# A change to a kernel

A Trainium2 kernel in raw Bass. Each change is traced through the code before it is run; then its result is given, and at the end why.

## The inputs

The reference program's inputs, by name, type and shape:

~~~text
x: float32 [4, 1024, 256]
ctx_2048: float32 [4, 64, 512]
L0_attn_w_qkva: float32 [256, 768]
L0_attn_gamma: float32 [256]
L0_xattn_Wq: float32 [256, 1024]
L0_xattn_Wkv: float32 [512, 2048]
L0_xattn_null_kv: float32 [2, 64]
L0_xattn_Wout: float32 [1024, 256]
L0_xattn_ln_scale: float32 [256]
L0_xattn_ln_bias: float32 [256]
L0_ffn_w_gate: float32 [1024, 256]
L0_ffn_w_up: float32 [1024, 256]
L0_ffn_w_down: float32 [256, 1024]
~~~

## The kernel

This version passes the check below. Parts that the changes do not touch are left out, as marked.

~~~python
from contextlib import ExitStack
import concourse.bass as bass
from concourse import mybir
F32 = mybir.dt.float32
F32R = mybir.dt.float32r
BF16 = mybir.dt.bfloat16
I16 = mybir.dt.int16
ALU = mybir.AluOpType
ACT = mybir.ActivationFunctionType
AX = mybir.AxisListType
P = 128
MAGIC = 12582912.0
QMAX = 127.0
CLIP = 1e-5
def decoder_layer(nc, x, ctx_in, w_qkva, gamma, Wq, Wkv, null_kv, Wout, ln_scale, ln_bias,
                  w_gate, w_up, w_down, out):
    B, N, D = x.shape
    MK, CTX = ctx_in.shape[1:]
    INNER = Wq.shape[1]
    DH = null_kv.shape[1]
    H = INNER // DH
# ... lines 22 to 24 left out
    KD = D // P
    GT = 4
    GN = GT * P
    NG = T // GT
    HC = INNER // P
    J = MK + 1
    HB = H // 2
    CC = CTX // P
    FC = FI // P
    BM = B * MK
    assert (KD, GT, DH, MK, H, N // GN) == (2, 4, 64, 64, 16, 2) and BM == 256 and HB * MK == 512
    x_t = x.rearrange("b n d -> (b n) d").rearrange("(t p) d -> p t d", p=P)
    out_t = out.rearrange("b n d -> (b n) d").rearrange("(t p) d -> p t d", p=P)
    with ExitStack() as stack:
# ... lines 39 to 45 left out
        def banks(b, n):
            return psum[:, b:b + n, :]
        xs = sbuf("xs", [P, T, D])
# ... lines 49 to 58 left out
        expo = sbuf("expo", [P, 2 * GT])
        wscale = sbuf("wscale", [P, 4])
        rstd2 = sbuf("rstd2", [P, T])
# ... lines 62 to 74 left out
        ve2 = sbuf("ve2", [P, GT])
# ... lines 76 to 93 left out
        with ExitStack() as early:
            region_w = early.enter_context(nc.sbuf_tensor("region_w", [P, KD * B * H * MK], F32))
            region_a = early.enter_context(nc.sbuf_tensor("region_a", [P, GT * D + 4 * KD * GN], F32))
            w1hi = early.enter_context(nc.sbuf_tensor("w1hi", [P, KD, 3 * D], F32R))
            w1lo = early.enter_context(nc.sbuf_tensor("w1lo", [P, KD, 3 * D], F32R))
            xT1hi = early.enter_context(nc.sbuf_tensor("xT1hi", [P, 2, KD, GN], F32R))
            xT1lo = early.enter_context(nc.sbuf_tensor("xT1lo", [P, 2, KD, GN], F32R))
            region_b = early.enter_context(nc.sbuf_tensor("region_b", [P, 2048 + 9216], F32))
# ... lines 102 to 106 left out
        region_d = sbuf("region_d", [P, 9216])
# ... lines 108 to 115 left out
        a = carve(region_a, [("xn", GD), ("hid", 2 * KD * GN), ("y", 2 * KD * GN)])
# ... lines 117 to 123 left out
        f = carve(region_b, [("wq", KD * INNER), ("wout", HC * D), ("ctx", 2 * CTX),
                             ("wv", CC * INNER), ("ctxT", CC * BM),
                             ("kvT", 4 * BM)])
        wq_raw = f["wq"].rearrange("p (k n) -> p k n", k=KD)
        wout = f["wout"].rearrange("p (c n) -> p c n", c=HC)
        ctx_raw = f["ctx"].rearrange("p (r n) -> p r n", r=2)
        wv = f["wv"].rearrange("p (k n) -> p k n", k=CC)
        ctxT = f["ctxT"].rearrange("p (k n) -> p k n", k=CC)
        xT1hi_flat = xT1hi[:, :, :, :].rearrange("p r k n -> p (r k n)")
        xT1lo_flat = xT1lo[:, :, :, :].rearrange("p r k n -> p (r k n)")
        ctxThi = xT1hi_flat[:, 0:CC * BM].rearrange("p (k n) -> p k n", k=CC)
        kvwhi = xT1hi_flat[:, CC * BM:].rearrange("p (r k n) -> p r k n", r=2, k=CC)
        kvwlo = xT1lo_flat[:, 0:CC * BM].rearrange("p (r k n) -> p r k n", r=2, k=CC)
# ... lines 137 to 145 stand in the diff
        def slot_of(h):
            return h - h % 4 + 2 * (h % 2) + (h % 4) // 2
        vw_flat = VW[:, :, :, :].rearrange("p b c n -> p (b c n)")
        wk = vw_flat[:, 0:CC * INNER].rearrange("p (k n) -> p k n", k=CC)
        wqT = vw_flat[:, CC * INNER:CC * INNER + HC * D].rearrange("p (c n) -> p c n", c=HC)
        xn1 = [a["xn"].rearrange("p (t d) -> p t d", t=GT),
               vw_flat[:, B * HC * D - GD:].rearrange("p (t d) -> p t d", t=GT)]
        WN = FI * D // P
        raw = [region_w[:, i * WN:(i + 1) * WN] for i in range(3)]
        at = 3 * WN
        tern = [region_w[:, at:at + WN // 2].bitcast(BF16), region_w[:, at + WN // 2:at + WN].bitcast(BF16),
                vw_flat[:, CC * INNER + HC * D:CC * INNER + HC * D + WN // 2].bitcast(BF16)]
        s = carve(region_d, [("y", 2 * D), ("z", 2 * D), ("nT", 2 * D // 2), ("nh", FI // 2), ("free", D),
                             ("xn", 4 * D), ("e", 2 * H * J), ("nhT", FI // 2), ("gap", 480),
                             ("p", 2 * H * MK), ("pT", HC * P)])
        xn2 = s["xn"].rearrange("p (r d) -> p r d", r=4)
# ... lines 162 to 168 left out
        nh_end = s["xn"][:, 0:FI // 2].bitcast(BF16)
        nhT3 = [r["nhT"].bitcast(BF16).rearrange("p (k n) -> p k n", k=FC) for r in (s, c)]
        nq3 = c["nq"].bitcast(I16)
# ... lines 172 to 177 left out
        wout_loaded = sem("wout_loaded")
        ctx_loaded = sem("ctx_loaded")
        wk_loaded = sem("wk_loaded")
        wv_loaded = sem("wv_loaded")
# ... lines 182 to 208 left out
        y_merged = sem("y_merged")
        x1_done = sem("x1_done")
        st2_done = sem("st2_done")
        mv2_done = sem("mv2_done")
        ve2_done = sem("ve2_done")
        rstd2_done = sem("rstd2_done")
        nmr2_done = sem("nmr2_done")
# ... lines 216 to 221 left out
        wqT_psum = sem("wqT_psum")
        wqT0_ready = sem("wqT0_ready")
        wqT1_ready = sem("wqT1_ready")
        nulls_negated = sem("nulls_negated")
# ... lines 226 to 245 left out
        tern_ready = sem("tern_ready")
        wT_ready = [sem(f"wT_ready{i}") for i in range(3)]
        xn2_ready = sem("xn2_ready")
# ... lines 249 to 304 left out
        def positive(value):
            return not isinstance(value, int) or value > 0
        def registers(eng, *values):
            return [value if isinstance(value, int) else eng.to_reg(value) for value in values]
        def exists(n, count):
            return not isinstance(n, int) or 0 <= n < count
        def upto(n, count):
            return min(n, count) if isinstance(n, int) else n
        def filling(n):
            return isinstance(n, int) and 0 <= n < 5
        late_pairs = VW[:, :, HC // 2:, :].rearrange("p b c n -> p b (c n)")
        wsum = VW[:, B - 1, HC - 1, :]
        def e_of(t):
            return late_pairs[:, 2 * t:2 * t + 2, 0:HB * J] if t < 2 else \
                e2[:, t % 2, :].rearrange("p (r n) -> p r n", r=2)
        def p_of(t):
            return p2[:, 1 - t % 2, :]
        def score_bank(t):
            return 6 if t < 2 else 0
        def gate_bank(n):
            return 4 if n < T - 2 else 0
        def nh_of(t):
# ... lines 327 to 334 stand in the diff
            return n >> 1
        def batch(n):
            b = n >> (TB.bit_length() - 1)
            return b if isinstance(b, int) else b.with_bounds(min_val=0, max_val=B - 1)
        def groups(step):
            for g in range(-2, NG + 2):
                step(g, g % 2)
        def steps(step):
            for n in range(T):
                step(n, n % 4)
        block = stack.enter_context(nc.Block())
        @block.sync
        def _(sp):
            def load_by_columns(i, w):
                for k in range(w.shape[1] // P):
                    at = k * w.shape[0]
                    sp.dma_start(raw[i][:, at:at + w.shape[0]].rearrange("p (o c) -> p o c", c=P),
                                 w[:, k * P:(k + 1) * P].rearrange("(o p) c -> p o c", p=P)).then_inc(ffn_loaded[i], 16)
            def weight_T(i, wT):
                sp.wait_ge(tern_ready, i + 1)
                sp.dma_start_transpose(wT[:, :, :].rearrange("p k (o c) -> p (k o) c", c=P), tern[i]).then_inc(wT_ready[i], 16)
            sp.dma_start(xs[:, GT * 0:GT * 1, :], x_t[:, GT * 0:GT * 1, :]).then_inc(x_loaded[0], 16)
            sp.dma_start(w1, w_qkva.rearrange("(k p) n -> p k n", p=P)) \
                .then_inc(w1_loaded, 16)
            sp.dma_start(gcol[:, :], gamma.rearrange("(k p) -> p k", p=P),
                 allow_slow_non_contiguous=True) \
                .then_inc(gcol_loaded, 16)
            sp.dma_start(xs[:, GT * 1:GT * 2, :], x_t[:, GT * 1:GT * 2, :]).then_inc(x_loaded[1], 16)
            sp.dma_start(xs[:, GT * 2:GT * 3, :], x_t[:, GT * 2:GT * 3, :]).then_inc(x_loaded[2], 16)
            load_by_columns(0, w_gate)
            load_by_columns(1, w_up)
            sp.dma_start(xs[:, GT * 3:, :], x_t[:, GT * 3:, :]).then_inc(x_loaded[3], 16)
            load_by_columns(2, w_down)
            sp.dma_start(ctx_raw, ctx_in.rearrange("b m c -> (b m) c").rearrange("(r p) c -> p r c", p=P)) \
                .then_inc(ctx_loaded, 16)
            sp.dma_start(wq_raw, Wq.rearrange("(k p) n -> p k n", p=P)) \
                .then_inc(wq_loaded, 16)
            sp.dma_start(wk, Wkv[:, 0:INNER].rearrange("(k p) n -> p k n", p=P)) \
                .then_inc(wk_loaded, 16)
            for i in range(2):
                sp.dma_start(nulls[0:DH, i:i + 1], null_kv[i].rearrange("(d o) -> d o", o=1)) \
# ... lines 376 to 385 stand in the diff
                .then_inc(ln_loaded, 16)
            def transpose_y(g):
                for plane in range(2):
                    sp.wait_ge(y_split, 2 * (g - WHOLE_Y) + plane + 1)
                    if g > WHOLE_Y:
                        sp.wait_ge(y_merged, 2 * (g - WHOLE_Y))
                    sp.dma_start_transpose(y_planes_T[:, plane, :, :], y_planes[:, plane, :]) \
                        .then_inc(y_plane_T[plane], 16)
            for g in range(WHOLE_Y, NG - 1):
                transpose_y(g)
            weight_T(0, wgT)
# ... lines 397 to 404 stand in the diff
                    sp.wait_ge(down_psum, t - 1)
                sp.dma_start_transpose(nhT3[t % 2], nh_of(t)).then_inc(nhT_ready[t % 2], 16)
            def transpose_z(t):
                sp.wait_ge(n3_ready, t + 1)
                if t > 1:
                    sp.wait_ge(up_psum, t - 1)
                sp.dma_start_transpose(nT3[:, t % 2, :, :], n3[:, t % 2, :]).then_inc(nT_ready[t % 2], 16)
            def store(t):
                sp.wait_ge(x3_done, t + 1)
                sp.dma_start(out_t[:, t, :], xs[:, t, :]).then_inc(stored, 16)
            def stages2_3(n, u4):
                if n == T - 1:
                    transpose_z(n - 3)
# ... lines 418 to 440 left out
            sp.wait_ge(stored, 16 * T)
        @block.gpsimd
        def _(pool):
            pool.memset(expo[:, 0:GT], -0.5).then_inc(consts_set, 1)
            pool.memset(expo[:, GT:2 * GT], 0.5).then_inc(consts_set, 1)
# ... lines 446 to 453 left out
            pool.memset(nvsel[:, :], 0.0).then_inc(nvsel_zero, 1)
            pool.wait_ge(consts_set, 2)
            def rounded(i):
                pool.wait_ge(wrecip_done, 1)
                pool.tensor_scalar(raw[i], raw[i], wrecip[:, (2, 3, 0)[i]:(2, 3, 0)[i] + 1], MAGIC, ALU.mult, ALU.add) \
                    .then_inc(magic_added, 1)
                pool.wait_ge(magic_added, i + 1)
                pool.tensor_scalar(raw[i], raw[i], 1.0, -MAGIC, ALU.mult, ALU.add).then_inc(round_done, 1)
            def split_context():
                pool.wait_ge(q_psum, NG)
                pool.wait_ge(ctxT_ready, 1)
                pool.tensor_copy(ctxThi, ctxT).then_inc(ctxT_hi_ready, 1)
                pool.wait_ge(ctxT_hi_ready, 1)
# ... lines 467 to 489 stand in the diff
                    pool.tensor_tensor(rows, rows, yTs, ALU.add).then_inc(x1_done, 1)
# ... lines 491 to 500 stand in the diff
                        .then_inc(nulls_negated, 1)
                    rounded(0)
                    rounded(1)
                if isinstance(g, int) and g == NG - 1:
                    rounded(2)
            groups(stage1)
            split_kvw(WHOLE)
# ... lines 508 to 513 stand in the diff
            pool.wait_ge(wout_loaded, 16)
            pool.tensor_tensor(wsum, wout[:, 0, :], wout[:, 1, :], ALU.add).then_inc(wout_summed, 1)
            for pair in range(2, HC):
                pool.wait_ge(wout_summed, pair - 1)
                pool.tensor_tensor(wsum, wsum, wout[:, pair, :], ALU.add).then_inc(wout_summed, 1)
            split_kvw(HC + 5)
            def add_output(t):
                v = t % 2
                pool.wait_ge(y2_ready, t + 1)
                pool.tensor_tensor(y2[:, v, :], y2[:, v, :], ls_bc[:, :], ALU.mult).then_inc(y2_scaled, 1)
                pool.wait_ge(y2_scaled, t + 1)
                pool.tensor_tensor(y2[:, v, :], y2[:, v, :], lb_bc[:, :], ALU.add).then_inc(y2_biased, 1)
                pool.wait_ge(y2_biased, t + 1)
                pool.tensor_tensor(xs[:, t, :], xs[:, t, :], y2[:, v, :], ALU.add).then_inc(x2_done, 1)
            def probabilities(t):
# ... lines 529 to 532 left out
                if t < 2:
                    if t == 1:
                        pool.wait_ge(kvw_ready, 2 * HC - WHOLE)
                    for hh in range(2):
                        heads = slice(hh * HB, (hh + 1) * HB)
                        pool.tensor_tensor(p_of(t).rearrange("p (h j) -> p h j", j=MK)[:, heads, :],
                                           e_of(t)[:, hh, :].rearrange("p (h j) -> p h j", j=J)[:, :, 0:MK],
                                           rden[:, v, heads].unsqueeze(2).broadcast_to([P, HB, MK]), ALU.mult) \
                            .then_inc(*((p_ready, 1) if hh == 1 else (p_first, 1)))
                else:
                    e = e2[:, v, :].rearrange("p (h j) -> p h j", j=J)
                    pool.tensor_tensor(p_of(t).rearrange("p (h j) -> p h j", j=MK), e[:, :, 0:MK],
                                       rden[:, v, :].unsqueeze(2).broadcast_to([P, H, MK]), ALU.mult) \
# ... lines 546 to 555 left out
            def deviation4(t):
# ... lines 557 to 560 left out
                pool.tensor_scalar(sc4[:, u, 0:1], mv4[:, u, 1:2], 1e-5, None, ALU.add).then_inc(ve4_done, 1)
                pool.wait_ge(ve4_done, t + 1)
                pool.tensor_tensor(sc4[:, u, 1:2], sc4[:, u, 0:1], expo[:, 0:1], ALU.pow).then_inc(rstd4_done, 1)
                pool.wait_ge(rstd4_done, t + 1)
                pool.tensor_scalar(sc4[:, u, 2:3], mv4[:, u, 0:1], sc4[:, u, 1:2], -1.0, ALU.mult, ALU.mult) \
                    .then_inc(nmr4_done, 1)
            def deviation3(t):
                u = t % 2
                pool.wait_ge(mv3_done, t + 1)
                pool.tensor_scalar(sc3[:, u, 0:1], mv3[:, u, 1:2], 1e-6, None, ALU.add).then_inc(ve3_done, 1)
                pool.wait_ge(ve3_done, t + 1)
                pool.tensor_tensor(sc3[:, u, 1:2], sc3[:, u, 0:1], expo[:, 0:1], ALU.pow).then_inc(rstd3_done, 1)
                pool.wait_ge(rstd3_done, t + 1)
                pool.tensor_scalar(sc3[:, u, 2:3], mv3[:, u, 0:1], sc3[:, u, 1:2], -1.0, ALU.mult, ALU.mult) \
                    .then_inc(nmr3_done, 1)
            def quantise_z(t):
                v = t % 2
                pool.wait_ge(qr_done, t + 1)
                pool.tensor_scalar(z3[:, v, :], z3[:, v, :], qr[:, v, 1:2], MAGIC, ALU.mult, ALU.add) \
# ... lines 580 to 583 left out
                pool.tensor_scalar(n3[:, v, :], z3[:, v, :], 1.0, -MAGIC, ALU.mult, ALU.add).then_inc(n3_ready, 1)
# ... lines 585 to 607 left out
            deviation4(T - 2)
            quantise_z(T - 3)
            deviation3(T - 1)
            cast_h(T - 6)
            add_output(T - 1)
            quantise_z(T - 2)
            deviation4(T - 1)
            cast_h(T - 5)
            quantise_z(T - 1)
            for t in range(T - 4, T - 1):
                cast_h(t)
        @block.scalar
        def _(act):
            act.preload_act_table(ACT.Sigmoid)
# ... lines 622 to 633 stand in the diff
                    act.wait_ge(y1_done, g)
                    for plane in range(2):
                        if g - 1 > WHOLE_Y:
                            act.wait_ge(y_plane_T[plane], 16 * (g - 1 - WHOLE_Y))
                        act.activation(y_planes[:, plane, :], y_plane(v, plane), ACT.Copy).then_inc(y_split, 1)
                if exists(g - 1, WHOLE_Y):
                    act.wait_ge(yT_psum, g)
                    if positive(g - 1):
                        act.wait_ge(x1_done, g - 1)
                    act.activation(yTs, banks(6, 2).rearrange("p b (t d) -> p (b t) d", d=D), ACT.Copy) \
                        .then_inc(yT_copied, 1)
                if exists(g, NG):
                    act.wait_ge(a_psum, g + 1)
                    if positive(2 * g):
# ... lines 648 to 650 left out
                    act.activation(hid[:, u, :, :], banks(2, 2), ACT.Sigmoid).then_inc(sig_ready, 1)
                if exists(g + 1, NG):
# ... lines 653 to 655 left out
                    act.activation(xT1hi[:, v, :, :], banks(0, 2), ACT.Copy).then_inc(xT1_hi, 1)
                if exists(g + 2, NG):
# ... lines 658 to 660 left out
                    for t in range(GT):
                        act.activation(xn1[u][:, t, :], xs[:, (g + 2) * GT + t, :], ACT.Identity,
                                       bias=nmr1[:, u, t:t + 1], scale=r1[:, u, t:t + 1]).then_inc(xn1_done, 1)
                if g in (1, 2, 3):
                    absum_of(g - 1)
                if g in (COPIED + 1, COPIED + 2):
                    merge_y(g - 1)
                if isinstance(g, int) and g == NG - 1:
                    act.wait_ge(ctxT_psum, 1)
                    act.activation(ctxT.rearrange("p k n -> p (k n)"), banks(0, 2).rearrange("p b n -> p (b n)"),
                                   ACT.Copy).then_inc(ctxT_ready, 1)
            act.wait_ge(w1_loaded, 16)
            act.wait_ge(gcol_loaded, 16)
# ... lines 674 to 684 stand in the diff
                    act.wait_ge(fold_psum, i - 3 if i - 4 < HC else HC + (i - 4 - HC) // 2 + 1)
# ... lines 686 to 693 stand in the diff
                for half_ in range(2):
                    at = slot_of(2 * i + half_) * MK
                    act.activation(Mhi[:, :, :, at:at + MK],
                                   bank(2 + 2 * (i % 2) + half_).rearrange("p (k b j) -> p k b j", k=KD, b=B),
                                   ACT.Copy).then_inc(m_hi, 1)
            def put_values_second(q):
                if q == 0:
                    act.wait_ge(wT_ready[2], 16)
                if q == 2:
                    act.wait_ge(p_ready, 2)
                act.wait_ge(fold_psum, HC + q + 1)
                for half_ in range(2):
                    act.activation(VW[:, 2:4, 2 * q + half_, :], bank(3 + 2 * half_).rearrange("p (b n) -> p b n", b=2),
                                   ACT.Copy).then_inc(vw_second, 1)
            def norm2(n, slot):
                act.activation(xn2[:, slot, :], xs[:, n, :], ACT.Identity, bias=nmr2[:, bass.ds(n, 1)],
                               scale=rstd2[:, bass.ds(n, 1)]).then_inc(xn2_ready, 1)
# ... lines 711 to 715 left out
            def xT2_pair(q, r):
# ... lines 717 to 719 left out
                act.activation(xT2hi[:, r, :, :], bank(6).rearrange("p (k n) -> p k n", k=KD), ACT.Copy) \
                    .then_inc(xT2_ready, 1)
            def norm_out(n, v):
# ... lines 723 to 725 left out
                act.activation(y2[:, v, :], bank(7, D), ACT.Identity, bias=sc3[:, v, 2:3],
                               scale=sc3[:, v, 1:2]).then_inc(y2_ready, 1)
            def silu_gate(n, v):
                if n < T - 2:
                    act.preload_act_table(ACT.Silu)
# ... lines 731 to 734 left out
                act.activation(hid3[v], banks(gate_bank(n), 2).rearrange("p b n -> p (b n)"), ACT.Silu,
                               scale=hzw[:, (n - 5) % 4, 2:3]).then_inc(silu_ready, 1)
            def quantise_h(t):
                if t < T - 6:
                    act.wait_ge(qr_done, t + 3)
                else:
                    act.wait_ge(qrh_done, t - (T - 6) + 1)
                if t > 0:
                    act.wait_ge(nh_ready, t)
                act.wait_ge(h_ready, t + 1)
                act.activation(nq3, hid3[t % 2], ACT.Copy, scale=qr[:, t % 2, 0:1]).then_inc(hq_done, 1)
            def norm3(n, v):
                act.wait_ge(nmr4_done, n - 2)
                if positive(n - 4):
# ... lines 749 to 765 stand in the diff
                act.wait_ge(sim_sub, 2 * t + 2)
                e = e_of(t) if t < 2 else e2[:, t % 2, :]
# ... lines 768 to 773 stand in the diff
            put_kvT(HC + 3)
            put_kvT(HC + 4)
            put_values_second(1)
            put_kvT(HC + 5)
            exponential(1)
            put_kvT(HC + 6)
            put_kvT(HC + 7)
            put_values_second(2)
# ... lines 782 to 787 stand in the diff
                u, v = u4 % 2, 1 - u4 % 2
                even = u4 % 2 == 0 and exists(n, T - 4)
                if n == T - 2:
                    act.preload_act_table(ACT.Silu)
                if n == T - 1:
                    silu_gate(n, v)
                if exists(n - 1, T):
                    norm_out(n, v)
                if exists(n, T):
                    act.wait_ge(pT0_psum, n + 1)
                    if positive(n):
                        act.wait_ge(out_psum, n)
                    act.activation(pT[:, 0:HC // 2, :], bank(4).rearrange("p (c n) -> p c n", n=P), ACT.Copy) \
                        .then_inc(pT0_ready, 1)
                    act.wait_ge(pT1_psum, n + 1)
                    act.activation(pT[:, HC // 2:HC, :], bank(5).rearrange("p (c n) -> p c n", n=P), ACT.Copy) \
# ... lines 804 to 834 left out
            act.activation(nhT3[(T - 1) % 2][:, 0:FC // 2, :].rearrange("p k n -> p (k n)"),
                           bank(4).bitcast(BF16)[:, 0:FI // 2], ACT.Copy).then_inc(last_T, 1)
        @block.vector
        def _(dve):
            def ternary(i):
                dve.wait_ge(round_done, i + 1)
                dve.tensor_scalar(tern[i], raw[i], 1.0, -1.0, ALU.min, ALU.max).then_inc(tern_ready, 1)
            def stats2(g):
                dve.wait_ge(x1_done, g + 1)
                for t in range(GT):
                    dve.bn_stats(st2[:, t, :], xs[:, g * GT + t, :]).then_inc(st2_done, 1)
                for t in range(GT):
                    dve.wait_ge(st2_done, GT * g + t + 1)
                    dve.bn_aggr(mv2[:, t, :], st2[:, t, :]).then_inc(mv2_done, 1)
                dve.wait_ge(mv2_done, GT * (g + 1))
                dve.tensor_scalar(ve2[:, :], mv2[:, :, 1], 1e-5, None, ALU.add).then_inc(ve2_done, 1)
            def shift2(g):
                dve.wait_ge(rstd2_done, g + 1)
# ... lines 853 to 858 stand in the diff
                                  ALU.subtract).then_inc(xT1_ready, 1)
            def stage1(g, u):
                v = 1 - u
                if exists(g + 2, NG):
                    dve.wait_ge(x_loaded[min(g + 2, 3) if isinstance(g, int) else 3], 16)
                    for t in range(GT):
                        dve.bn_stats(st1[:, t, :], xs[:, (g + 2) * GT + t, :]).then_inc(st1_done, 1)
                    for t in range(GT):
                        count, = registers(dve, GT * (g + 2) + t + 1)
                        dve.wait_ge(consts_set, 2)
                        dve.wait_ge(st1_done, count)
                        dve.bn_aggr(mv1[:, t, :], st1[:, t, :]).then_inc(mv1_done, 1)
                    dve.wait_ge(mv1_done, GT * (g + 3))
                    dve.tensor_scalar(pw_in[:, 0:GT], mv1[:, :, 1], 1e-5, None, ALU.add).then_inc(pw_in_set, 1)
                    dve.tensor_scalar(pw_in[:, GT:2 * GT], mv1[:, :, 1], 0.0, None, ALU.max) \
# ... lines 874 to 885 stand in the diff
                    dve.scalar_tensor_tensor(out=nrm[:, 0, :], in0=pw_out[:, 0:GT], scalar=D ** 0.5,
                                             in1=pw_out[:, GT:2 * GT], op0=ALU.mult, op1=ALU.mult) \
                        .then_inc(nrm_done, 1)
                    dve.wait_ge(nrm_done, 3 * (g + 2) + 1)
                    dve.tensor_scalar(nrm[:, 1, :], nrm[:, 0, :], 1e-12, None, ALU.max).then_inc(nrm_done, 1)
                    dve.wait_ge(nrm_done, 3 * (g + 2) + 2)
                    dve.reciprocal(nrm[:, 2, :], nrm[:, 1, :]).then_inc(nrm_done, 1)
                    dve.wait_ge(nrm_done, 3 * (g + 2) + 3)
                    if positive(GT * (g + 1)):
                        dve.wait_ge(xn1_done, GT * (g + 1))
                    dve.scalar_tensor_tensor(out=r1[:, u, :], in0=pw_out[:, 0:GT], scalar=D ** 0.5,
                                             in1=nrm[:, 2, :], op0=ALU.mult, op1=ALU.mult) \
                        .then_inc(r1_done, 1)
                    dve.wait_ge(r1_done, g + 3)
                    dve.scalar_tensor_tensor(out=nmr1[:, u, :], in0=mv1[:, :, 0], scalar=-1.0, in1=r1[:, u, :],
                                             op0=ALU.mult, op1=ALU.mult).then_inc(nmr1_done, 1)
                if isinstance(g, int) and g == -2:
                    for k in range(KD):
                        dve.wait_ge(w1_hi, k + 1)
                        dve.scalar_tensor_tensor(out=w1lo[:, k, :], in0=w1[:, k, :], scalar=gcol[:, k:k + 1],
                                                 in1=w1hi[:, k, :].bitcast(F32), op0=ALU.mult,
                                                 op1=ALU.subtract).then_inc(w1_split, 1)
                if isinstance(g, int) and g == NG - 1:
                    ternary(0)
                if isinstance(g, int) and g == NG:
                    ternary(2)
                if exists(g, NG):
# ... lines 913 to 916 left out
                    for k in range(KD):
                        dve.tensor_tensor_scan(out=hid[:, u, k, :], data0=hid[:, u, k, :], data1=bank(4 + k),
                                               initial=hid[:, v, k, GN - 1:GN] if u == 1 else 0.0,
                                               op0=ALU.mult, op1=ALU.add).then_inc(hid_done, 1)
                if exists(g + 1, NG) and not (isinstance(g, int) and g == -1):
                    xT1_lesser(g + 1, v)
                if exists(g, NG):
                    dve.wait_ge(q_psum, g + 1)
                    dve.wait_ge(hid_done, 2 * g + 2)
                    if positive(g - 1) and g - 2 < WHOLE_Y:
                        dve.wait_ge(yT_psum, g - 1)
                    elif positive(g - 1):
                        dve.wait_ge(y_split, 2 * (g - 1 - WHOLE_Y))
                    dve.tensor_tensor(y1[:, u, :, :], banks(2, 2), hid[:, u, :, :], ALU.mult) \
# ... lines 931 to 942 stand in the diff
                    dve.tensor_scalar(wscale[:, 2:4], bank(6, 2), 1.0 / (FI * D), CLIP, ALU.mult, ALU.max) \
                        .then_inc(wscale_done, 1)
                    dve.tensor_scalar(wscale[:, 0:2], psum[:, 6, 2:3].broadcast_to([P, 2]), 1.0 / (FI * D), CLIP,
                                      ALU.mult, ALU.max).then_inc(wscale_done, 1)
                    dve.wait_ge(wscale_done, 2)
                    dve.reciprocal(wrecip[:, :], wscale[:, :]).then_inc(wrecip_done, 1)
            groups(stage1)
            def put_keys_lo(i):
                for half_ in range(2):
                    at = slot_of(2 * i + half_) * MK
                    dve.wait_ge(m_hi, 2 * i + half_ + 1)
                    dve.tensor_tensor(Mlo[:, :, :, at:at + MK],
                                      bank(2 + 2 * (i % 2) + half_).rearrange("p (k b j) -> p k b j", k=KD, b=B),
                                      Mhi[:, :, :, at:at + MK].bitcast(F32), ALU.subtract).then_inc(m_lo, 1)
            def put_values_first(q):
                if q == 0:
                    dve.wait_ge(wT_ready[2], 16)
                if q == 2:
                    dve.wait_ge(p_ready, 1)
                dve.wait_ge(fold_psum, HC + q + 1)
                for half_ in range(2):
                    dve.tensor_copy(VW[:, 0:2, 2 * q + half_, :], bank(2 + 2 * half_).rearrange("p (b n) -> p b n", b=2)) \
                        .then_inc(vw_first, 1)
            def xT2_lesser(q, r):
                dve.wait_ge(xT2_ready, q + 1)
                dve.tensor_tensor(xT2lo[:, r, :, :], bank(6).rearrange("p (k n) -> p k n", k=KD), xT2hi[:, r, :, :].bitcast(F32),
                                  ALU.subtract).then_inc(xT2_lo_ready, 1)
            for i in range(HC):
# ... lines 971 to 976 stand in the diff
                dve.wait_ge(sim_psum, 2 * n + hh + 1)
                if hh == 0:
                    if positive(n):
                        dve.wait_ge(shift_done, n)
                    if positive(n - 1):
                        dve.wait_ge(p_ready, n - 1)
                dve.tensor_reduce(mx[:, hh, :], scores, AX.X, ALU.max).then_inc(max_done, 1)
                dve.wait_ge(max_done, 2 * n + hh + 1)
                if hh == 1:
                    null = e_of(n).rearrange("p r (h j) -> p r h j", j=J)[:, :, :, MK]
                    dve.tensor_scalar(null, mx[:, :, :], 0.0, None, ALU.max).then_inc(shift_done, 1)
                dve.scalar_tensor_tensor(out=e[:, :, 0:MK], in0=mx[:, hh, :].unsqueeze(2).broadcast_to([P, HB, MK]),
                                         scalar=0.0, in1=scores, op0=ALU.max, op1=ALU.subtract).then_inc(sim_sub, 1)
            def exp_sum(n, slot):
                dve.wait_ge(exp_done, n + 1)
                if n < 2:
                    dve.tensor_reduce(den[:, :].rearrange("p (r h) -> p r h", r=2),
                                      e_of(n).rearrange("p r (h j) -> p r h j", j=J), AX.X, ALU.add).then_inc(den_done, 1)
                else:
                    dve.tensor_reduce(den[:, :], e2[:, slot, :].rearrange("p (h j) -> p h j", j=J), AX.X, ALU.add) \
# ... lines 997 to 1012 left out
            row = slice(DH // 2, DH // 2 + 1)
# ... lines 1014 to 1016 left out
            def hidden_layer(n, v):
# ... lines 1018 to 1020 left out
                dve.scalar_tensor_tensor(out=hid3[v], in0=banks(2, 2).rearrange("p b n -> p (b n)"),
                                         scalar=hzw[:, (n - 5) % 4, 3:4], in1=hid3[v], op0=ALU.mult, op1=ALU.mult) \
# ... lines 1023 to 1027 left out
            def hidden_weight(t, v):
                dve.tensor_scalar(hzw[:, (t + 2) % 4, 0:1], qs[:, v, 0:1], wscale[:, 0:1], None, ALU.mult) \
                    .then_inc(hw_done, 1)
            def stats4(t):
# ... lines 1032 to 1034 left out
                dve.bn_stats(st4[:, t % 2, :], xs[:, t, :]).then_inc(st4_done, 1)
# ... lines 1036 to 1042 left out
            def scales(t, hidden_too):
# ... lines 1044 to 1048 left out
                dve.tensor_scalar(qs[:, v, both], amax[:, v, both], CLIP, 1.0 / QMAX, ALU.max, ALU.mult) \
# ... lines 1050 to 1052 left out
                if hidden_too:
                    dve.tensor_tensor(hzw[:, t % 4, :].rearrange("p (r c) -> p r c", r=2),
                                      wscale[:, :].rearrange("p (r c) -> p r c", r=2),
                                      qs[:, v, :].unsqueeze(2).broadcast_to([P, 2, 2]), ALU.mult).then_inc(zw_done, 1)
                else:
                    dve.tensor_scalar(hzw[:, t % 4, 2:4], wscale[:, 2:4], qs[:, v, 1:2], None, ALU.mult) \
                        .then_inc(zw_done, 1)
            def scale_h(t):
                v = t % 2
                dve.wait_ge(hmax_done, t + 1)
                dve.tensor_scalar(qs[:, v, 0:1], amax[:, v, 0:1], CLIP, 1.0 / QMAX, ALU.max, ALU.mult) \
# ... lines 1064 to 1067 left out
            def residual(n):
# ... lines 1069 to 1073 left out
                dve.scalar_tensor_tensor(out=xs[:, n, :], in0=bank(5, D), scalar=hzw[:, (n + 2) % 4, 0:1],
                                         in1=xs[:, n, :], op0=ALU.mult, op1=ALU.add) \
                    .then_inc(x3_done, 1)
            def stages2_3(n, u4):
                u, v = u4 % 2, 1 - u4 % 2
                head = isinstance(n, int) and n < 5
# ... lines 1080 to 1154 left out
            dve.tensor_scalar(row, row, qr[:, (T - 1) % 2, 0:1], MAGIC, ALU.mult, ALU.add).then_inc(last_scaled, 1)
            dve.wait_ge(last_scaled, 1)
            dve.wait_ge(nhT_ready[(T - 1) % 2], 16 * ((T - 1) // 2))
            dve.tensor_scalar(nh_of(T - 1), row, 1.0, -MAGIC, ALU.mult, ALU.add).then_inc(last_quantised, 1)
# ... lines 1159 to 1166 left out
        def _(pe):
# ... lines 1168 to 1173 left out
            def kv_T(i):
                if positive(i - 1):
                    pe.wait_ge(kvT_ready, i - 1)
                if i < WHOLE:
                    pe.wait_ge(ctxT_ready, 1)
                    pe.wait_ge(wk_loaded, 16)
                    group(bank(i % 2, BM), [(wk[:, k, i * P:(i + 1) * P], ctxT[:, k, :]) for k in range(CC)]) \
# ... lines 1181 to 1184 left out
                for j, (w, c_) in enumerate(((kvwhi, ctxThi), (kvwhi, ctxTlo), (kvwlo, ctxThi))):
                    if j == 2:
                        pe.wait_ge(kvw_ready, i - WHOLE + 1)
                    for k in range(CC):
                        mm = pe.matmul(bank(i % 2, BM), w[:, i % 2, k, :], c_[:, k, :], start=j == 0 and k == 0,
                                       stop=j == 2 and k == CC - 1)
                mm.then_inc(fT_psum, 1)
            def stage1(g, u):
# ... lines 1193 to 1202 left out
                if exists(g, NG):
# ... lines 1204 to 1208 left out
                if g == NG:
                    kv_T(0)
                if exists(g - 1, WHOLE_Y):
# ... lines 1212 to 1220 left out
                if exists(g, NG):
# ... lines 1222 to 1226 left out
                if exists(g + 1, NG):
# ... lines 1228 to 1235 left out
                if isinstance(g, int) and g == NG - 1:
                    pe.wait_ge(ctx_loaded, 16)
                    pe.wait_ge(xT1_ready, NG)
                    for k in range(CC):
# ... lines 1240 to 1243 left out
                if exists(g, NG):
# ... lines 1245 to 1247 left out
                if g == 5:
                    pe.wait_ge(absum_done, 3)
                    pe.wait_ge(yT_copied, WHOLE_Y)
                    group(bank(6, 3), [(ones[:, :], absum[:, :])]).then_inc(tot_psum, 1)
            groups(stage1)
            def wq_T(part):
# ... lines 1254 to 1257 left out
                mm.then_inc(wqT_psum, 1)
            def fold_keys(i):
                pe.wait_ge(wqT0_ready, 1)
                pe.wait_ge(wqT1_ready, 1)
# ... lines 1262 to 1265 left out
                for k in range(KD):
                    for half_ in range(2):
                        rows = slice(half_ * DH, (half_ + 1) * DH)
                        mm = pe.matmul(psum[:, first + half_, k * BM:(k + 1) * BM], wqT[rows, i, k * P:(k + 1) * P],
                                       kvT[rows, i % 4, :], start=True, stop=True)
                mm.then_inc(fold_psum, 1)
            def fold_values(q):
                pe.wait_ge(wout_loaded, 16)
# ... lines 1274 to 1278 left out
                for b in range(B):
                    if q > 0 and b == B // 2:
                        pe.wait_ge(vw_second, 2 * q)
                    for half_ in range(2):
                        for column in range(2):
                            rows, pair = slice(half_ * DH, (half_ + 1) * DH), 2 * q + column
                            mm = pe.matmul(psum[column * MK:(column + 1) * MK, 2 + 2 * half_ + b // 2,
                                                (b % 2) * D:(b % 2 + 1) * D],
                                           kvT[rows, pair % 4, b * MK:(b + 1) * MK], wout[rows, pair, :],
# ... lines 1288 to 1303 left out
            pe.wait_ge(y1_done, NG)
            wq_T(0)
            pe.wait_ge(hid_done, 2 * NG)
# ... lines 1307 to 1464 left out
~~~

## The check

Each version is built for the chip and then run in the instruction-level simulator with its race detector on. The run must end, and the outputs must be finite and agree with the reference within bounds. A version can fail by a data race, a semaphore race, a deadlock, NaN or inf, wrong values, a read of memory that it has not written, or a refusal by the build. The simulator fills memory that was never written with NaN and refuses most reads of bytes that still belong to an earlier tile.

## Change 1, to the kernel above

~~~diff
--- before.py
+++ after.py
@@ -137,9 +137,8 @@
         ctxTlo = xT1lo_flat[:, CC * BM:].rearrange("p (k n) -> p k n", k=CC)
         kvT = f["kvT"].rearrange("p (r n) -> p r n", r=4)
         yTs = f["kvT"].rearrange("p (t d) -> p t d", t=GT)
-        y_planes = f["wv"][:, 0:KD * GN].bitcast(I16).rearrange("p (s n) -> p s n", s=2)
-        y_planes_T = f["wv"][:, KD * GN:2 * KD * GN].bitcast(I16).rearrange("p (s j d) -> p s j d", s=2, d=P)
-        yTs_planes = f["wv"][:, 2 * KD * GN:3 * KD * GN]
+        y_planes = f["wout"][:, 0:KD * GN].bitcast(I16).rearrange("p (s n) -> p s n", s=2)
+        y_planes_T = f["wout"][:, KD * GN:2 * KD * GN].bitcast(I16).rearrange("p (s j d) -> p s j d", s=2, d=P)
         COPIED = 5
         WHOLE_Y = 4
         WHOLE = 4
@@ -327,8 +326,10 @@
             return nh_end if t >= T - 6 and t % 2 == 0 else nh3
         def y_plane(u, plane):
             return a["y"][:, u * KD * GN:(u + 1) * KD * GN].bitcast(I16).rearrange("p (n s) -> p n s", s=2)[:, :, plane]
-        def merged_plane(plane):
-            return yTs_planes.bitcast(I16).rearrange("p (t k d s) -> p k t d s", t=GT, k=KD, s=2)[:, :, :, :, plane]
+        def rows_of_y(g):
+            return f["kvT"] if g < NG - 2 else a["xn"] if g < NG - 1 else f["ctx"]
+        def merged_plane(g, plane):
+            return rows_of_y(g).bitcast(I16).rearrange("p (t k d s) -> p k t d s", t=GT, k=KD, s=2)[:, :, :, :, plane]
         def turned_plane(plane):
             return y_planes_T[:, plane, :, :].rearrange("p (k t) d -> p k t d", k=KD)
         def half(n):
@@ -376,10 +377,8 @@
                     .then_inc(null_loaded, 16)
                 sp.dma_start(nulls[DH:P, i:i + 1], null_kv[i].rearrange("(d o) -> d o", o=1)) \
                     .then_inc(null_loaded, 16)
-            wv_rows = Wkv[:, INNER:2 * INNER].rearrange("(k p) n -> p k n", p=P)
-            sp.dma_start(wv[:, CC - 1:, :], wv_rows[:, CC - 1:, :]).then_inc(wv_loaded, 16)
-            sp.dma_start(wout, Wout.rearrange("(c p) n -> p c n", p=P)) \
-                .then_inc(wout_loaded, 16)
+            sp.dma_start(wv, Wkv[:, INNER:2 * INNER].rearrange("(k p) n -> p k n", p=P)) \
+                .then_inc(wv_loaded, 16)
             sp.dma_start(ls_bc[:, :], ln_scale.rearrange("(o d) -> o d", o=1).broadcast_to([P, D])) \
                 .then_inc(ln_loaded, 16)
             sp.dma_start(lb_bc[:, :], ln_bias.rearrange("(o d) -> o d", o=1).broadcast_to([P, D])) \
@@ -397,8 +396,9 @@
             weight_T(1, wuT)
             transpose_y(NG - 1)
             weight_T(2, wdT)
-            sp.wait_ge(x1_done, NG)
-            sp.dma_start(wv[:, 0:CC - 1, :], wv_rows[:, 0:CC - 1, :]).then_inc(wv_loaded, 16)
+            sp.wait_ge(y_merged, 2 * (NG - WHOLE_Y))
+            sp.dma_start(wout, Wout.rearrange("(c p) n -> p c n", p=P)) \
+                .then_inc(wout_loaded, 16)
             def transpose_h(t):
                 sp.wait_ge(nh_ready, t + 1)
                 if t > 1:
@@ -467,23 +467,24 @@
                 pool.tensor_tensor(ctxTlo, ctxT, ctxThi.bitcast(F32), ALU.subtract).then_inc(ctxT_lo_ready, 1)
             def split_kvw(i):
                 w = (wk if i < HC else wv)[:, :, (i % HC) * P:(i % HC + 1) * P]
-                pool.wait_ge(wk_loaded if i < HC else wv_loaded, 16 if i < HC else 32)
+                pool.wait_ge(wk_loaded if i < HC else wv_loaded, 16)
                 if i > WHOLE + 1:
                     pool.wait_ge(fT_psum, i - 1)
                 pool.tensor_copy(kvwhi[:, i % 2, :, :], w).then_inc(kvw_hi, 1)
                 pool.wait_ge(kvw_hi, i - WHOLE + 1)
                 pool.tensor_tensor(kvwlo[:, i % 2, :, :], w, kvwhi[:, i % 2, :, :].bitcast(F32), ALU.subtract) \
                     .then_inc(kvw_ready, 1)
+            def deviation2(g):
+                pool.wait_ge(ve2_done, g + 1)
+                pool.tensor_tensor(rstd2[:, g * GT:(g + 1) * GT], ve2[:, :], expo[:, 0:GT], ALU.pow).then_inc(rstd2_done, 1)
             def stage1(g, u):
                 if exists(g + 2, NG):
                     pool.wait_ge(pw_in_set, 2 * (g + 2) + 2)
                     pool.tensor_tensor(pw_out[:, :], pw_in[:, :], expo[:, :], ALU.pow).then_inc(pw_done, 1)
                 if g == NG:
                     split_context()
-                if exists(g - 2, NG):
-                    pool.wait_ge(ve2_done, g - 1)
-                    pool.tensor_tensor(rstd2[:, (g - 2) * GT:(g - 1) * GT], ve2[:, :], expo[:, 0:GT], ALU.pow) \
-                        .then_inc(rstd2_done, 1)
+                if exists(g - 2, NG - 1):
+                    deviation2(g - 2)
                 if exists(g - 1, WHOLE_Y):
                     pool.wait_ge(yT_copied, g)
                     rows = xs[:, (g - 1) * GT:g * GT, :]
@@ -491,10 +492,10 @@
                 elif exists(g - 1, COPIED):
                     for plane in range(2):
                         pool.wait_ge(y_plane_T[plane], 16)
-                        pool.tensor_copy(merged_plane(plane), turned_plane(plane)).then_inc(y_merged, 1)
+                        pool.tensor_copy(merged_plane(g - 1, plane), turned_plane(plane)).then_inc(y_merged, 1)
                     pool.wait_ge(y_merged, 2)
                     rows = xs[:, (g - 1) * GT:g * GT, :]
-                    pool.tensor_tensor(rows, rows, yTs_planes.rearrange("p (t d) -> p t d", t=GT), ALU.add).then_inc(x1_done, 1)
+                    pool.tensor_tensor(rows, rows, yTs, ALU.add).then_inc(x1_done, 1)
                 if isinstance(g, int) and g == NG - 2:
                     pool.wait_ge(null_loaded, 64)
                     pool.tensor_scalar(nulls_neg[:, :], nulls[:, :], -1.0, 0.0, ALU.mult, ALU.add) \
@@ -508,6 +509,8 @@
             split_kvw(WHOLE + 1)
             for i in range(WHOLE + 2, HC + 5):
                 split_kvw(i)
+                if i == HC + 2:
+                    deviation2(NG - 1)
             pool.wait_ge(nvsel_zero, 1)
             for row in (0, DH // 2):
                 pool.tensor_copy(nvsel[:, row:row + 1], nulls[:, 1:2]).then_inc(nv_set, 1)
@@ -622,12 +625,12 @@
             def absum_of(i):
                 act.wait_ge(ffn_loaded[i], FFN_LOADS[i])
                 act.activation(tern[i], raw[i], ACT.Abs, accum_out=absum[:, i:i + 1]).then_inc(absum_done, 1)
-            def merge_y(g):
-                for plane in range(2):
+            def merge_y(g, planes=(0, 1)):
+                for plane in planes:
                     act.wait_ge(y_plane_T[plane], 16 * (g - WHOLE_Y + 1))
                     if plane == 0:
                         act.wait_ge(x1_done, g)
-                    act.activation(merged_plane(plane), turned_plane(plane), ACT.Copy).then_inc(y_merged, 1)
+                    act.activation(merged_plane(g, plane), turned_plane(plane), ACT.Copy).then_inc(y_merged, 1)
             def stage1(g, u):
                 v = 1 - u
                 if exists(g - 1, NG) and g - 1 >= WHOLE_Y:
@@ -674,11 +677,6 @@
             for k in range(KD):
                 act.activation(w1hi[:, k, :], w1[:, k, :], ACT.Copy, scale=gcol[:, k:k + 1]).then_inc(w1_hi, 1)
             groups(stage1)
-            act.preload_act_table(ACT.Exp)
-            act.wait_ge(wqT_psum, 1)
-            act.activation(wqT[:, 0:HC // 2, :].rearrange("p c n -> p (c n)"),
-                           banks(2, 2).rearrange("p b n -> p (b n)"), ACT.Copy, scale=DH ** -0.5) \
-                .then_inc(wqT0_ready, 1)
             def put_kvT(i):
                 act.wait_ge(fT_psum, i + 1)
                 if positive(i - 3):
@@ -686,8 +684,15 @@
                 null = 0 if i < HC else 1
                 act.activation(kvT[:, i % 4, :], bank(i % 2, BM), ACT.Identity, bias=nulls_neg[:, null:null + 1]) \
                     .then_inc(kvT_ready, 1)
+            act.wait_ge(nulls_negated, 1)
+            put_kvT(0)
+            act.wait_ge(wqT_psum, 1)
+            act.activation(wqT[:, 0:HC // 2, :].rearrange("p c n -> p (c n)"),
+                           banks(2, 2).rearrange("p b n -> p (b n)"), ACT.Copy, scale=DH ** -0.5) \
+                .then_inc(wqT0_ready, 1)
             def put_keys_hi(i):
                 if i == 0:
+                    act.wait_ge(tern_ready, 3)
                     act.wait_ge(wT_ready[0], 16)
                     act.wait_ge(wT_ready[1], 16)
                 act.wait_ge(fold_psum, i + 1)
@@ -749,17 +754,15 @@
                     act.wait_ge(n3_ready, n - 4)
                 act.activation(z3[:, v, :], xs[:, n - 3, :], ACT.Identity, bias=sc4[:, v, 2:3],
                                scale=sc4[:, v, 1:2]).then_inc(z_ready, 1)
-            act.wait_ge(nulls_negated, 1)
-            put_kvT(0)
             for i in range(HC):
                 put_kvT(i + 1)
                 if i == HC - 1:
                     xT2_pair(0, 0)
-                if i == 0:
-                    merge_y(NG - 1)
                 put_keys_hi(i)
+                if i in (1, 2):
+                    merge_y(NG - 1, (i - 1,))
                 if i == 5:
-                    act.wait_ge(nmr2_done, NG)
+                    act.wait_ge(nmr2_done, 1)
                     norm2_pair(0, 0)
             def exponential(t):
                 act.wait_ge(shift_done, t + 1)
@@ -768,6 +771,7 @@
                 act.activation(e, e, ACT.Exp, scale=-1.0).then_inc(exp_done, 1)
             put_kvT(HC + 1)
             put_kvT(HC + 2)
+            act.preload_act_table(ACT.Exp)
             norm2_pair(1, 1)
             exponential(0)
             put_values_second(0)
@@ -782,6 +786,7 @@
             xT2_pair(1, 1)
             act.wait_ge(vnull_psum, 1)
             act.activation(vnull[:, :], psum[0:NR, 7, 0:D], ACT.Copy).then_inc(vnull_hi, 1)
+            act.wait_ge(nmr2_done, NG)
             norm2(4, 0)
             put_values_second(3)
             def stages2_3(n, u4):
@@ -853,6 +858,16 @@
                 dve.scalar_tensor_tensor(out=nmr2[:, g * GT:(g + 1) * GT], in0=mv2[:, :, 0], scalar=-1.0,
                                          in1=rstd2[:, g * GT:(g + 1) * GT], op0=ALU.mult, op1=ALU.mult) \
                     .then_inc(nmr2_done, 1)
+            def add_y(g):
+                rows = xs[:, g * GT:(g + 1) * GT, :]
+                dve.wait_ge(y_merged, 2 * (g + 1 - WHOLE_Y))
+                dve.tensor_tensor(rows, rows, rows_of_y(g).rearrange("p (t d) -> p t d", t=GT), ALU.add) \
+                    .then_inc(x1_done, 1)
+            def query_weights():
+                dve.wait_ge(wqT_psum, 2)
+                dve.tensor_scalar(wqT[:, HC // 2:HC, :].rearrange("p c n -> p (c n)"),
+                                  banks(4, 2).rearrange("p b n -> p (b n)"), DH ** -0.5, None, ALU.mult) \
+                    .then_inc(wqT1_ready, 1)
             def xT1_lesser(g, slot):
                 dve.wait_ge(xT1_hi, g + 1)
                 dve.tensor_tensor(xT1lo[:, slot, :, :], banks(0, 2), xT1hi[:, slot, :, :].bitcast(F32),
@@ -874,12 +889,11 @@
                         .then_inc(pw_in_set, 1)
                 if isinstance(g, int) and g == -1:
                     xT1_lesser(g + 1, v)
-                if exists(g - 2, NG) and g - 2 >= COPIED:
-                    rows = xs[:, (g - 2) * GT:(g - 1) * GT, :]
-                    dve.wait_ge(y_merged, 2 * (g - 1 - WHOLE_Y))
-                    dve.tensor_tensor(rows, rows, yTs_planes.rearrange("p (t d) -> p t d", t=GT), ALU.add) \
-                        .then_inc(x1_done, 1)
-                if exists(g - 2, NG):
+                if g == NG:
+                    query_weights()
+                if exists(g - 2, NG - 1) and g - 2 >= COPIED:
+                    add_y(g - 2)
+                if exists(g - 2, NG - 1):
                     stats2(g - 2)
                 if exists(g + 2, NG):
                     dve.wait_ge(pw_done, g + 3)
@@ -931,12 +945,7 @@
                         .then_inc(y1_done, 1)
                 if isinstance(g, int) and g == NG - 1:
                     ternary(1)
-                if isinstance(g, int) and g == NG:
-                    dve.wait_ge(wqT_psum, 2)
-                    dve.tensor_scalar(wqT[:, HC // 2:HC, :].rearrange("p c n -> p (c n)"),
-                                      banks(4, 2).rearrange("p b n -> p (b n)"), DH ** -0.5, None, ALU.mult) \
-                        .then_inc(wqT1_ready, 1)
-                if exists(g - 2, NG):
+                if exists(g - 2, NG - 1):
                     shift2(g - 2)
                 if g == 5:
                     dve.wait_ge(tot_psum, 1)
@@ -971,6 +980,12 @@
                 if i == HC - 1:
                     xT2_lesser(0, 0)
                 put_keys_lo(i)
+                if i == 3:
+                    add_y(NG - 1)
+                if i == 4:
+                    stats2(NG - 1)
+                if i == HC - 1:
+                    shift2(NG - 1)
             def softmax_half(n, hh, u):
                 scores = bank(score_bank(n) + hh).rearrange("p (h j) -> p h j", j=MK)
                 e = e_of(n)[:, hh, :].rearrange("p (h j) -> p h j", j=J)
~~~

### Trace

1. Hunks in order.
 - y_planes and y_planes_T move from `f["wv"]` to `f["wout"]`; yTs_planes goes.
 - `rows_of_y(g)` picks kvT, `a["xn"]` or ctx.
 - sp loads all of wv early, and wout late behind y_merged.
 - split_kvw waits for wv_loaded 16. deviation2(7) moves behind split_kvw(10). The pool merges group 4 into kvT.
 - act: merge_y takes planes; put_kvT(0) precedes the wqT copy; the Exp preload is later; tern_ready 3 is waited for; merge_y(7) is split over i = 1, 2; nmr2_done 1 replaces NG, with NG before `norm2(4, 0)`.
 - dve: add_y and query_weights are named; query_weights goes ahead of add_y(6); add_y(7), stats2(7), shift2(7) go to i = 3, 4, 7 of the key loop.

2. Sizes. B = 4, D = 256, T = 32, NG = 8, HC = 8. ctxThi and kvwhi fill 2048 words, so CC = 4. wout holds HC*D = 2048 words; y_planes takes 0:1024, y_planes_T 1024:2048. Each exact. kvT is 1024, `a["xn"]` is GD = 1024, ctx is 2*512 = 1024; one group of y is GT*D = 1024. All three destinations fit. Region_b totals 2048+2048+1024+4096+1024+1024 = 11264, as allocated.

3. wout against the planes. Act first writes y_planes at step 5 and nothing earlier now loads wout. The last readers of y_planes_T are the two copies of merge_y(7). y_merged counts 2 (pool, group 4), 4, 6, 8. sp waits for `2 * (NG - WHOLE_Y)` = 8, and each merge follows the completion of its transpose (y_plane_T 64 for group 7). The wout DMA therefore lands after all reads and writes of the planes. Both printed consumers wait for wout_loaded 16.

4. wv. One DMA now, one increment of 16, and split_kvw waits for 16. No printed line of the new version touches wv before that. Whether some omitted carve put early data there cannot be seen.

5. Group 4 in kvT. Does the pool overwrite yTs while its own add of group 3 reads it? At pool step 5, deviation2(3) comes first and waits for ve2_done 4, which follows stats2(3) and its wait for x1_done 4. So the add of group 3 has finished, across all Q7 cores. The pool then waits for y_merged 2 before the add.

6. Group 5 in kvT. merge_y(5) at act step 6 waits for x1_done 5, so the pool's read is over. dve add_y(5) at step 7 waits for y_merged 4. Next writer of kvT is put_kvT(0), now earlier. Before it, act at step 7 ran merge_y(6), whose plane 0 waits for x1_done 6, the completion of add_y(5). That orders it.

7. Group 6 in `a["xn"]`. The last normalised group there is 6 (u = 0 at step 4). Its transposes are read through banks 0 and 1 at step 5 by act's own xT1_hi copy (its wait is left out), and act copies group 7 at step 6. The merge is at the end of step 7, well behind. Reader: add_y(6) at dve step 8, wait y_merged 6. Which late tensor overlays region_a is left out; by size, Mlo (8192 words) would match region_a 5120 plus w1hi and w1lo 1536 each. Its printed writer is dve put_keys_lo, after stats2(6) has waited for x1_done 7. No clash follows.

8. Group 7 in ctx. The transposes of ctx precede ctxT_psum 1, waited for by act at step 7. Merge plane 0 runs at i = 1, plane 1 at i = 2; dve add_y(7) comes at i = 3 with a wait for 8. No printed instruction writes ctx again.

9. query_weights first. It waits for wqT_psum 2. PE's kv_T(0), wq_T(0) and wq_T(1) need y1_done 8 and hid_done 16, both from dve step 7, and ctxT_ready from act step 7. Nothing in that chain needs dve step 8. Bank 4/5's scan reads are behind hid_done 16. What did the old order give for free? fold_keys could not start until ternary(2) had finished with raw[2], since wqT1_ready came behind it. Mhi appears to lie on region_w (8192 words each), which holds raw[2]. The added `act.wait_ge(tern_ready, 3)` restores this. ternary(2) needs round_done 3 from pool step 7, so no cycle.

10. Act start. put_kvT(0) needs fT_psum 1 from kv_T(0) and nulls_negated from pool step 6. PE does not need wqT0_ready for it. fold_keys still waits for both wqT halves.

11. Loop by hand. i = 0: put_kvT(1), put_keys_hi(0) with wT_ready[0] and [1]; sp issues both before transpose_y(7), which waits for y_merged 6, already given. i = 1: merge plane 0 waits for y_plane_T[0] 64 and x1_done 7, from dve step 8; dve has no need of act's i = 1 there. i = 2: put_keys_hi(2) needs m_lo of i = 0, then plane 1. dve i = 3: put_keys_lo(3) needs m_hi 8, behind both merges, so add_y(7) runs. i = 4: stats2(7) gives ve2_done 8; ve2 was last read for group 6 and shift2(6) waited for rstd2_done 7.

12. Can shift2(7) and deviation2(7) block each other? The pool reaches deviation2(7) after split_kvw(10), which waits for fT_psum 9, that is kv_T(8). Act at i = 7 does put_kvT(8), which waits for fT_psum 9, before put_keys_hi(7); dve's put_keys_lo(7) needs that m_hi. So kv_T(8) has completed before dve reaches shift2(7). rstd2_done 8 arrives and dve goes on. The other pool waits before it, wv_loaded and kvw_hi, do not need dve.

13. nmr2_done 1. norm2_pair(0,0) and (1,1) cover tiles 0 to 3 by their names and the following norm2(4, 0); their bodies are left out. Group 0 is tiles 0 to 3. Tile 4 waits for NG = 8, given by shift2(7), which dve issues before any softmax. dve writes other columns of nmr2 meanwhile.

14. Tables. Between the old and new Exp preload act uses only Copy and Identity; the Trainium skill's ScalarE page says cheap functions such as these are in every set. Exp is loaded before exponential(0). New dve add_y has two SBUF inputs starting at partition 0, which is legal and in one quadrant.

15. Weighing. No fault was found. The riskiest new access is merge_y(7) into ctx with the wout load over the planes, closed by `sp.wait_ge(y_merged, 2 * (NG - WHOLE_Y))` and `dve.wait_ge(y_merged, 2 * (g + 1 - WHOLE_Y))`. The residual risk lies in omitted carves. The forecast is a pass.

Verdict before the run: it passes the check (chance of passing: 87 in 100).

### Result

The version failed with a data race.

~~~text
RaceCondition: Single-core race (core 0)
WRITE(region_d) without proper synchronization with prior op READ(region_b) which is DVE instruction #242, but this WRITE is only synchronized with DVE instructions through #241.
Prior Instruction I-3033 : DVE TensorTensor wait:S[y_merged]>=8 out=[dt.float32@xs_set+7168:[[8192, 128], [1, 1024]]] in=[dt.float32@xs_set+7168:[[8192, 128], [1, 1024]], dt.float32@region_b_set+4096:[[11264, 128], [1, 1024]]] op=AluOpType.add  update:S[x1_done]++1
Current Instruction I-1669 : ACT Activation wait:S[nmr2_done]>=1 out=[dt.float32@region_d_set+2048:[[9216, 128], [1, 256]]] in=[dt.float32@xs_set:[[8192, 128], [1, 256]], dt.float32@nmr2_set:[[32, 128], [1, 1]], dt.float32@rstd2_set:[[32, 128], [1, 1]], 0] func=ActivationFunctionType.Identity  update:S[xn2_ready]++1
~~~

## Trying a fix

DVE #242, `add_y(NG - 1)`, reads `region_b` 4096:5120, which is `ctx` after 2048 words of `wq` and 2048 of `wout`. ACT writes `xn` at `region_d` + 2048. The report of a clash and the size `2048 + 9216` make it likely that `region_d` overlays the last 9216 words of `region_b`; then `xn` is exactly `ctx`. `norm2_pair(0, 0)` runs at act `i == 5`. The old wait `nmr2_done` >= NG followed `add_y(7)`; the new one for 1 proves only `shift2(0)`. The key pipeline orders ACT through #241, likely the last `put_keys_lo(3)` subtract, one instruction short of `add_y(7)`. A repair can order the first `xn2` write behind that read. A wait for `x1_done` NG does so and keeps the early start before `shift2(7)`; later `xn2` writes follow it on ACT.

~~~diff
--- before.py
+++ after.py
@@ -764,4 +764,5 @@
                 if i == 5:
                     act.wait_ge(nmr2_done, 1)
+                    act.wait_ge(x1_done, NG)
                     norm2_pair(0, 0)
             def exponential(t):
~~~

`x1_done` reaches exactly 8 with `add_y(7)`, so the wait names the racing read. No cycle follows: DVE reaches it after `put_keys_lo(3)`, and the `y_merged` count of 8 comes from act at `i` = 1 and 2, both before `i == 5`. No space changes. Of the other overlays by size, `e` on `wv` and `pT` on `kvT` have much later writers. What remains is a second race in left-out lines that the old NG wait also covered. Chance of passing: 86 in 100.

The patched version passed the check.

The run confirms that the wait closes the reported race and that no further fault shows in the check; the patched version was not run on a chip. The patch cures the fault: `act.wait_ge(x1_done, NG)` names the read's completion. It gives up the overlap of ACT's first tile pair with `add_y(7)`, while the freedom from `stats2(7)` and `shift2(7)` stays. The placement of `region_d` over `region_b` was a guess at left-out lines, marked as likely.

## Why change 1 failed

The rule that decides the case, that unsynchronised access to one memory by engines running on their own is a real hazard, is on the Trainium skill's architecture page. Before the change, `act.wait_ge(nmr2_done, NG)` ordered the first `xn2` write behind the last add: `shift2(7)` follows `stats2(7)`, which waits for all eight groups of x1. That add then read its operand from `wv`. Change 1 moved the operand into `ctx`, where `xn2` appears to lie, and lowered the wait to 1. A chip could add normalised values of tile 0 into xs instead of y (not run).

The trace in hindsight. Step 13 went wrong. It judged `act.wait_ge(nmr2_done, 1)` only by which columns of nmr2 tiles 0 to 3 need, and never listed what else the old NG wait had ordered. Step 8 had closed on "No printed instruction writes ctx again" without following aliases: `region_d = sbuf("region_d", [P, 9216])` comes after the allocation of `region_b`, and its size is the second term of `2048 + 9216`. That was enough to ask where `xn2` lands.

Step 7 had weighed late tensors over region_a, but the same question was not put to region_b. Comparing ACT at i = 5 with DVE's add at i = 3 would have shown that no printed ACT wait covers the add. Step 15 named the ctx access as riskiest, yet closed it with `y_merged` waits, which order the merges before the read and not a later write after it.

To carry over. When a change lowers a semaphore wait, list every access that the old value ordered. When it moves a buffer into memory that later tensors reuse, check that the first overlaying write is ordered, directly or through other waits, after the last read of the moved buffer.
